# Attention stage: value-plane splitting through a staging tile, ones columns moved to the front of the stationary value tiles, probability-split semaphores kept per parity, output stores spread over steps, and a turn's value products issued inside a projection

A Trainium2 kernel in raw Bass, reviewed for correctness before it was run.

## The reference

~~~python
import numpy as np
import jax
import jax.numpy as jnp
def _softmax(x, axis=-1):
    return jax.nn.softmax(x, axis=axis)
def _gelu(x):
    return jax.nn.gelu(x, approximate=True)
def _silu(x):
    return jax.nn.silu(x)
def _sigmoid(x):
    return jax.nn.sigmoid(x)
def _layernorm(x, axis=-1, eps=1e-05):
    m = jnp.mean(x, axis=axis, keepdims=True)
    v = jnp.var(x, axis=axis, keepdims=True)
    return (x - m) / jnp.sqrt(v + eps)
def _scatter_add(tgt, idx, src, axis=0):
    return tgt.at[idx].add(src)
def _segment_sum(src, seg, n):
    return jax.ops.segment_sum(src, seg, n)
kernel_name = 'mk_recurrent_d1_jaxref_r8_95ae8a'
def setup_inputs(seed: int=0):
    np.random.seed(seed)
    _w = jnp.asarray
    def _L0_attn_setup():
        import jax, jax.numpy as jnp
        import numpy as np
        D_MODEL, N_HEADS, LATENT, ROPE = (512, 128, 64, 64)
        HEAD_DIM = D_MODEL // N_HEADS
        B, S = (2, 128)
        key = jax.random.key(seed)
        ks = jax.random.split(key, 9)
        def w(k, i, o):
            return jax.random.normal(k, (i, o), dtype=jnp.float32) * (1.0 / np.sqrt(i))
        return {'x': jax.random.normal(ks[0], (B, S, D_MODEL), dtype=jnp.float32), 'Wq_down': w(ks[1], D_MODEL, LATENT), 'Wq_up': w(ks[2], LATENT, N_HEADS * HEAD_DIM), 'Wq_rope': w(ks[3], D_MODEL, N_HEADS * ROPE), 'Wkv_down': w(ks[4], D_MODEL, LATENT), 'Wk_up': w(ks[5], LATENT, N_HEADS * HEAD_DIM), 'Wv_up': w(ks[6], LATENT, N_HEADS * HEAD_DIM), 'Wk_rope': w(ks[7], D_MODEL, ROPE), 'Wo': w(ks[8], N_HEADS * HEAD_DIM, D_MODEL)}
    _L0_attn_in = _L0_attn_setup()
    def _L0_ffn_setup():
        import jax, jax.numpy as jnp
        import numpy as np
        LORA_SCALING = 1.0 / 2.0
        def _qlora_linear(x, wq, A, B):
            w = jnp.tile(wq, (1, 4))
            base = x @ w.T
            lora = x @ A.T @ B.T
            return base + lora * LORA_SCALING
        key = jax.random.key(seed)
        ks = jax.random.split(key, 10)
        d, h, r = (512, 1376, 2)
        return {'x': jax.random.normal(ks[0], (16, 1, d), dtype=jnp.float32), 'w1q': jax.random.normal(ks[1], (h, d // 4), dtype=jnp.float32) * 0.02, 'a1': jax.random.normal(ks[2], (r, d), dtype=jnp.float32) * 0.02, 'b1': jax.random.normal(ks[3], (h, r), dtype=jnp.float32) * 0.02, 'w3q': jax.random.normal(ks[4], (h, d // 4), dtype=jnp.float32) * 0.02, 'a3': jax.random.normal(ks[5], (r, d), dtype=jnp.float32) * 0.02, 'b3': jax.random.normal(ks[6], (h, r), dtype=jnp.float32) * 0.02, 'w2q': jax.random.normal(ks[7], (d, h // 4), dtype=jnp.float32) * 0.02, 'a2': jax.random.normal(ks[8], (r, h), dtype=jnp.float32) * 0.02, 'b2': jax.random.normal(ks[9], (d, r), dtype=jnp.float32) * 0.02}
    _L0_ffn_in = _L0_ffn_setup()
    _d = {'L0_attn_x': _L0_attn_in['x'], 'L0_attn_Wq_down': _L0_attn_in['Wq_down'], 'L0_attn_Wq_up': _L0_attn_in['Wq_up'], 'L0_attn_Wq_rope': _L0_attn_in['Wq_rope'], 'L0_attn_Wkv_down': _L0_attn_in['Wkv_down'], 'L0_attn_Wk_up': _L0_attn_in['Wk_up'], 'L0_attn_Wv_up': _L0_attn_in['Wv_up'], 'L0_attn_Wk_rope': _L0_attn_in['Wk_rope'], 'L0_attn_Wo': _L0_attn_in['Wo'], 'L0_ffn_w1q': _L0_ffn_in['w1q'], 'L0_ffn_a1': _L0_ffn_in['a1'], 'L0_ffn_b1': _L0_ffn_in['b1'], 'L0_ffn_w3q': _L0_ffn_in['w3q'], 'L0_ffn_a3': _L0_ffn_in['a3'], 'L0_ffn_b3': _L0_ffn_in['b3'], 'L0_ffn_w2q': _L0_ffn_in['w2q'], 'L0_ffn_a2': _L0_ffn_in['a2'], 'L0_ffn_b2': _L0_ffn_in['b2']}
    _x0 = _d['L0_attn_x']
    _d['L0_attn_x'] = jax.random.normal(jax.random.fold_in(jax.random.key(seed), 1), (8, 256, 512), dtype=_x0.dtype)
    del _x0
    return _d
def reference(L0_attn_x, L0_attn_Wq_down, L0_attn_Wq_up, L0_attn_Wq_rope, L0_attn_Wkv_down, L0_attn_Wk_up, L0_attn_Wv_up, L0_attn_Wk_rope, L0_attn_Wo, L0_ffn_w1q, L0_ffn_a1, L0_ffn_b1, L0_ffn_w3q, L0_ffn_a3, L0_ffn_b3, L0_ffn_w2q, L0_ffn_a2, L0_ffn_b2):
    def _L0_attn_ref(x, Wq_down, Wq_up, Wq_rope, Wkv_down, Wk_up, Wv_up, Wk_rope, Wo):
        import jax, jax.numpy as jnp
        import numpy as np
        D_MODEL, N_HEADS, LATENT, ROPE = (512, 128, 64, 64)
        HEAD_DIM = D_MODEL // N_HEADS
        B, S = (2, 128)
        b, s, _ = x.shape
        c_q = x @ Wq_down
        c_kv = x @ Wkv_down
        q_c = (c_q @ Wq_up).reshape(b, s, N_HEADS, HEAD_DIM)
        q_r = (x @ Wq_rope).reshape(b, s, N_HEADS, ROPE)
        k_c = (c_kv @ Wk_up).reshape(b, s, N_HEADS, HEAD_DIM)
        v_c = (c_kv @ Wv_up).reshape(b, s, N_HEADS, HEAD_DIM)
        k_r = x @ Wk_rope
        scale = jnp.asarray((HEAD_DIM + ROPE) ** 0.5, x.dtype)
        scores = (jnp.einsum('bqhd,bkhd->bhqk', q_c, k_c) + jnp.einsum('bqhd,bkd->bhqk', q_r, k_r)) / scale
        attn = jax.nn.softmax(scores, axis=-1)
        out = jnp.einsum('bhqk,bkhd->bqhd', attn, v_c)
        out = out.reshape(b, s, N_HEADS * HEAD_DIM)
        return out @ Wo
    def _L0_ffn_ref(x, w1q, a1, b1, w3q, a3, b3, w2q, a2, b2):
        import jax, jax.numpy as jnp
        import numpy as np
        LORA_SCALING = 1.0 / 2.0
        def _qlora_linear(x, wq, A, B):
            w = jnp.tile(wq, (1, 4))
            base = x @ w.T
            lora = x @ A.T @ B.T
            return base + lora * LORA_SCALING
        gate = jax.nn.silu(_qlora_linear(x, w1q, a1, b1))
        up = _qlora_linear(x, w3q, a3, b3)
        return _qlora_linear(gate * up, w2q, a2, b2)
    x = L0_attn_x
    xn = _layernorm(x, axis=-1)
    s = _L0_attn_ref(xn, L0_attn_Wq_down, L0_attn_Wq_up, L0_attn_Wq_rope, L0_attn_Wkv_down, L0_attn_Wk_up, L0_attn_Wv_up, L0_attn_Wk_rope, L0_attn_Wo)
    g = _silu(_L0_ffn_ref(xn, L0_ffn_w1q, L0_ffn_a1, L0_ffn_b1, L0_ffn_w3q, L0_ffn_a3, L0_ffn_b3, L0_ffn_w2q, L0_ffn_a2, L0_ffn_b2))
    x = x + s * g
    return x
_drawn_inputs = setup_inputs
def setup_inputs(seed=0):
    import zlib
    import numpy as np
    out = dict(_drawn_inputs(seed))
    spreads = {}
    factors = {}
    for name, (base, spread) in spreads.items():
        noise = np.random.default_rng([zlib.crc32(name.encode()), seed]).standard_normal(out[name].shape)
        drawn = base * np.exp(spread * noise) if base else spread * noise
        out[name] = jnp.asarray(drawn.astype(out[name].dtype))
    for name, factor in factors.items():
        out[name] = (out[name] * factor).astype(out[name].dtype)
    return out
~~~

## The kernel before

This version passed the check below.

Parts that the change does not touch are left out, as marked.

~~~python
import concourse.bass as bass
from concourse import mybir
from contextlib import ExitStack
F32 = mybir.dt.float32
F32R = mybir.dt.float32r
F16 = mybir.dt.float16
BF16 = mybir.dt.bfloat16
ALU = mybir.AluOpType
ACT = mybir.ActivationFunctionType
AX = mybir.AxisListType
B, S, D = 8, 256, 512
T = B * S
H, HD, LAT, ROPE = 128, 4, 64, 64
KD = D // 128
GH, SH = 16, 4
G, NS = H // GH, GH // SH
PH = 2
G2 = H // (PH * NS)
NBP = B // 2
NT = G2 * NBP
SCALE = float(HD + ROPE) ** -0.5
FF = 1376
RANK = 2
FB = FF // 4
FR = [128, 128, FB - 256]
CH = 512
NC = T // CH
NE = 13
NST = 6
EPS = 1e-5
LATE = {1: (8, 9), 2: (10, 11), 3: (12,)}
AT_PROBS, AT_W, AT_P, AT_KC, AT_CIN, AT_SLOTS, AT_KX, AT_A2 = 65536, 98304, 118784, 136192, 152576, 154624, 195584, 210336
SPLIT_FROM = 2 * NS
ROWS = 32
NV, NL = 2 * HD + 2, 6 * HD + 2
SHIFT = 46.0
def region(nc, offset, *tensors):
    ctx = ExitStack()
    with ctx:
        if offset:
            ctx.enter_context(nc.sbuf_tensor(f"below_{tensors[0][0]}", [128, offset // 4], F32))
        return [ctx.enter_context(nc.sbuf_tensor(name, shape, dt)) for name, shape, dt in tensors]
# ... lines 43 to 51 left out
class AttentionSemaphores:
    def __init__(self, sem, ct_lo, w_ready):
# ... lines 54 to 61 left out
        self.mrow_in = [sem(f"mrow_in{i}") for i in range(2)]
def hold(eng, passed, semaphore, value):
    eng.wait_ge(semaphore, value)
    eng.sem_inc(passed, 1)
# ... lines 66 to 68 left out
def load_w(sp, w_stage, wq_rope, g, s, w_staged):
    sp.dma_start(w_stage[:, s % 2, :, :],
                 wq_rope[bass.ds(g // 2, 1), s].rearrange("o p (k a n) -> (o p) k a n", k=KD, a=2)
                 [:, :, bass.ds(g % 2, 1), :].rearrange("p k a n -> p k (a n)")).then_inc(w_staged[s % 2], 16)
def tiles_stored(eng, stored, tiles):
    for i in range(NST):
# ... lines 75 to 77 left out
def load_c(sp, c_dram, c_in, g, bp, c_loaded):
    for a in range(2):
        sp.dma_start(c_in[64 + 32 * a:96 + 32 * a, :],
                     c_dram[a, bass.ds(32 * g, 32), bp * CH:(bp + 1) * CH]).then_inc(c_loaded, 16)
def attn_ffn_layer(nc, x, wq_down, wq_up, wq_rope, wkv_down, wk_up, wv_up, wk_rope, wo,
                   w1qT, a1T, b1T, w3qT, a3T, b3T, w2qT, a2T, b2T, out):
    v_dram = nc.dram_tensor("v_scratch", [T, H * HD], F32, kind="Internal").ap()
    c_dram = nc.dram_tensor("c_scratch", [2, H * HD, T], F32, kind="Internal").ap()
    s_dram = nc.dram_tensor("s_scratch", [128, T], F32, kind="Internal").ap()
    o_dram = nc.dram_tensor("o_scratch", [G2, PH, 2, ROWS, T], F32, kind="Internal").ap()
    r_dram = nc.dram_tensor("r_scratch", [2, H, CH], F32, kind="Internal").ap()
# ... lines 89 to 91 left out
    with top:
        def sb(ctx, name, shape, dt=F32):
            return ctx.enter_context(nc.sbuf_tensor(name, shape, dt))
        def sem(name):
            return top.enter_context(nc.semaphore(name))
# ... lines 97 to 167 left out
def project_inputs(nc, sb, sem, passed, x_tok, wq_down, wkv_down, wk_rope, a1T, a3T, wv_up, wq_up, wk_up, v_dram, c_dram, s_dram,
                   xh, xl, kc, krlh, c_in, ident, w_stage, wh, wl, wq_rope, w_staged, w_hi, w_ready, probs, stage,
                   stored, c_loaded, ct_hi, ct_lo, ct_copy, lora_raw, pre, mk, own, xn_even, xs_sum):
    NTL = CH // 128
# ... lines 172 to 174 left out
    with ctx:
# ... lines 176 to 191 left out
        ev = [ctx.enter_context(nc.psum_tensor(f"ev{i}", [128, 512], F32)) for i in range(4)]
        tp = [ctx.enter_context(nc.psum_tensor(f"tp{i}", [128, 512], F32)) for i in range(2)]
        cp = ctx.enter_context(nc.psum_tensor("cp", [128, CH], F32))
        kp = ctx.enter_context(nc.psum_tensor("kp", [128, CH], F32))
# ... lines 196 to 224 left out
        def wait_tile(eng, u):
            done = sum(by_vector(v) == by_vector(u) for v in range(u + 1))
            eng.wait_ge(dve_tiles if by_vector(u) else act_tiles, done)
        def by_launch(t, a, j):
            return t[:, a, :].rearrange("p (g s j r) -> p g s j r", g=G, s=NS, j=2)[:, :, :, j, :]
# ... lines 230 to 242 left out
        def empty_tile(act, u):
            act.wait_ge(ev_done, u + 1)
            if u >= NST:
                act.wait_ge(stored[u % NST], 16 * (u // NST))
            nc.scalar.activation(stage[:, u % NST, :], ev[u % NE % 4][:, :], ACT.Copy).then_inc(act_tiles, 1)
        def sync(sp, first_content):
            for i in range(NTL):
# ... lines 250 to 328 left out
        def scalar(act):
            def hi_transposed(c, i):
                act.wait_ge(transposed, c * NTL + i + 1)
                nc.scalar.activation(xh[:, :, c * CH + i * 128:c * CH + i * 128 + 128],
                                     tp[i % 2][:, :].rearrange("p (k n) -> p k n", k=KD),
                                     ACT.Copy).then_inc(xh_done, 1)
            def root(c):
                ts = slice(c * NTL, (c + 1) * NTL)
                act.wait_ge(var_ready, c + 1)
                nc.scalar.activation(std[:, ts], var[:, ts], ACT.Sqrt).then_inc(std_ready, 1)
            def chunk(c):
                xs = slice(c * CH, (c + 1) * CH)
                act.wait_ge(c_done, c + 1)
                wait(act, ev_done, c * NE)
                nc.scalar.activation(cs[0:64, 0, :], cp[0:64, :], ACT.Copy).then_inc(c_hi, 1)
                nc.scalar.activation(cs[64:128, 1, :], cp[64:128, :], ACT.Copy).then_inc(c_hi, 1)
                act.wait_ge(pre.kr_done, c + 1)
                nc.scalar.activation(krh[:, xs], kp[0:64, :], ACT.Copy).then_inc(pre.krh_done, 1)
                nc.scalar.activation(lora_raw[:, xs], kp[64:128, :], ACT.Copy).then_inc(pre.lora_raw_done, 1)
                for n in range(NE if c + 1 < NC else LATE[1][0]):
                    u = c * NE + n
# ... lines 350 to 354 left out
            act.wait_ge(small_loaded, 48)
            nc.scalar.activation(wsh[:, :, 0:128], ws[:, :, 0:128], ACT.Copy).then_inc(ws_hi, 1)
            for i in range(NTL):
                hi_transposed(0, i)
                if i == 1:
                    act.wait_ge(a_copied, 6)
                    nc.scalar.activation(wsh[:, :, 128:256], ws[:, :, 128:256], ACT.Copy).then_inc(ws_hi, 1)
            act.wait_ge(up_loaded, 96)
            for a in range(2):
                for j in range(2):
                    nc.scalar.activation(by_group(uph, a, j), by_launch(up_raw, a, j), ACT.Copy).then_inc(up_hi, 1)
            nc.scalar.activation(vh[:, :], up_raw[:, 2, :], ACT.Copy).then_inc(up_hi, 1)
            root(1)
            for c in range(NC):
# ... lines 369 to 371 left out
                if c == 1:
                    act.wait_ge(c_loaded, 32)
                    nc.scalar.activation(kc[64:128, 0:CH], c_in[64:128, :], ACT.Copy).then_inc(ct_hi, 1)
        def vector(dve):
            steps = [0]
            def link(ins):
                steps[0] += 1
                ins.then_inc(dve_step, 1)
                dve.wait_ge(dve_step, steps[0])
            def statistics(c):
                lo, hi = c * NTL, (c + 1) * NTL
# ... lines 383 to 400 left out
            def normalise(c):
                for i in range(NTL):
# ... lines 403 to 406 left out
                    nc.vector.tensor_scalar(xn[c % 2][:, i, :], x_in[:, n, :], mv[:, n, 0:1], rs[:, 3, n:n + 1],
                                            ALU.subtract, ALU.mult).then_inc(pre.xn_ready, 1)
            def lo_transposed(c, i):
                dve.wait_ge(xh_done, c * NTL + i + 1)
                xs = slice(c * CH + i * 128, c * CH + i * 128 + 128)
                nc.vector.tensor_tensor(xl[:, :, xs], tp[i % 2][:, :].rearrange("p (k n) -> p k n", k=KD),
                                        xh[:, :, xs], ALU.subtract).then_inc(xl_done, 1)
            def chunk(c):
                xs = slice(c * CH, (c + 1) * CH)
                dve.wait_ge(c_hi, 2 * c + 1)
                nc.vector.tensor_tensor(cs[64:128, 0, :], cp[0:64, :], cs[0:64, 0, :], ALU.subtract).then_inc(c_lo, 1)
                dve.wait_ge(c_hi, 2 * c + 2)
                nc.vector.tensor_tensor(cs[0:64, 1, :], cp[64:128, :], cs[64:128, 1, :], ALU.subtract).then_inc(c_lo, 1)
                if c + 1 < NC:
                    normalise(c + 1)
                dve.wait_ge(pre.krh_done, c + 1)
                nc.vector.tensor_tensor(krlh[0:64, xs], kp[0:64, :], krh[:, xs], ALU.subtract).then_inc(pre.krl_done, 1)
                for n in range(NE if c + 1 < NC else LATE[1][0]):
                    u = c * NE + n
# ... lines 426 to 458 left out
            for c in range(NC):
                chunk(c)
                if c == 1:
                    dve.wait_ge(ct_hi, 1)
                    nc.vector.tensor_tensor(kc[64:128, 2 * CH:3 * CH], c_in[64:128, :], kc[64:128, 0:CH],
                                            ALU.subtract).then_inc(ct_lo, 1)
        def raise_up(pe, c, n):
            a, i = n // NTL, slice((n % NTL) * 128, (n % NTL) * 128 + 128)
# ... lines 467 to 482 left out
        def tensor(pe):
            def transpose(c, i):
# ... lines 485 to 489 left out
                last.then_inc(transposed, 1)
            def project(c, dst, lo, done):
                xs = slice(c * CH, (c + 1) * CH)
                for k in range(KD):
# ... lines 494 to 497 left out
                for k in range(KD):
                    last = nc.tensor.matmul(dst[:, :], wsl[:, k, lo:lo + 128], xh[:, k, xs],
                                            start=False, stop=(k == KD - 1))
                last.then_inc(done, 1)
            def busy(n):
                for _ in range(n):
# ... lines 504 to 528 left out
def attention(nc, sb, sem, at_sems, passed, xh, xl, kc, krlh, c_in, probs, w_stage, wh, wl, wq_rope, w_staged, w_hi,
              w_ready, ident, unit, pf, pw, v_dram, c_dram, o_dram, stored, c_loaded, ct_hi, ct_lo, ct_copy, pre, store_tile, empty_tile, raise_up):
    KC = 64 + 3 * HD * PH
    STEPS = NBP * NS
    ctx = ExitStack()
    with ctx:
# ... lines 535 to 540 left out
        va1 = sb(ctx, "va1", [128, NS, 2, PH, NV])
        mx = sb(ctx, "mx", [128, 2, 16], F32R)
        mrow = sb(ctx, "mrow", [16, 2, 128], F32R)
        o_sb = sb(ctx, "o_sb", [128, 2, S])
        warm = sb(ctx, "warm", [128, 8])
        vb = sb(ctx, "vb", [128, NS, 4, PH, NL], BF16)
        content = [c[64:128, :].rearrange("p (i n) -> p i n", i=4) for c in (kc, kx)]
        krh = kc[0:64, :]
        st = ctx.enter_context(nc.psum_tensor("st", [128, 2, 2, PH * S], F32))
        sx = ctx.enter_context(nc.psum_tensor("sx", [128, 2, 512], F32))
        pj = ctx.enter_context(nc.psum_tensor("pj", [128, 2 * S], F32))
        ob = ctx.enter_context(nc.psum_tensor("ob", [128, 2, S], F32))
        def bank(k):
# ... lines 554 to 557 left out
        FILLS = 3 * (NS + 1)
# ... lines 559 to 565 left out
        mt_done = sem("mt_done")
        unit_ready = sem("unit_ready")
        mrow_ready = sem("mrow_ready")
        mrow_in = at_sems.mrow_in
        st_done = at_sems.st_done
        exp_done = sem("exp_done")
        hi_done = [sem(f"hi_done{kt}") for kt in range(2)]
        lo_done = [sem(f"lo_done{kt}") for kt in range(2)]
        v_step = sem("v_step")
        v_loaded = sem("v_loaded")
        vx_ready = sem("vx_ready")
        av_done = at_sems.av_done
        o_evac = at_sems.o_evac
        o_stored = at_sems.o_stored
        class At:
            def __init__(self, g, first, last):
                self.g, self.first, self.last = g, first, last
            def live(self, k):
                return (k >= 0 or not self.first) and (k < STEPS or not self.last)
            def step(self, k):
                return self.g * STEPS + k
            def turn(self, k):
                return self.g * NBP + k // NS
            def split(self, k):
                return k < 0 if self.last else k >= SPLIT_FROM or not self.first
            def parts(self, k):
                return self.step(k) - SPLIT_FROM + 1
        def groups(eng, body, head, tail):
            at = At(0, True, False)
            for k in range(STEPS):
                body(at, k)
                head(eng, k)
            with eng.Fori(1, G2 - 1) as g:
# ... lines 599 to 602 left out
            for k in range(STEPS + 7):
                body(at, k)
                tail(eng, k)
        def load_content(sp, at, k, heads=PH):
            s, u, bp = k % NS, at.step(k), (k // NS) % NBP
            c = content[(k // NS) % 2]
# ... lines 609 to 629 left out
        def sync(sp, head, tail):
# ... lines 631 to 648 left out
                             .rearrange("(n p) d -> p n d", p=128)).then_inc(v_loaded, 16)
            def next_content(at, k):
                bp = (k // NS + 1) % NBP
                if at.first and bp:
                    tiles_stored(sp, stored, range(NE * bp, NE * bp + 8))
                load_c(sp, c_dram, c_in, at.g if bp else at.g + 1, bp, c_loaded)
            def store_o(at, k):
                bp = (k // NS) % NBP
                g = at.g if k >= 0 else at.g - 1
                hold(sp, passed, o_evac, at.turn(k) + 1)
                for h in range(2):
                    b = 2 * bp + h
                    for q in range(2):
                        sp.dma_start(o_dram[bass.ds(g, 1), :, q, :, b * S:(b + 1) * S].rearrange("a e p n -> (a e) p n"),
                                     o_sb[64 * h:64 * h + 64, q, :]).then_inc(o_stored, 16)
            def stage_w(g, s, ready):
                hold(sp, passed, w_ready, ready)
                load_w(sp, w_stage, wq_rope, g, s, w_staged)
            def body(at, k):
                if k % 2 and at.live(k - 3) and not (at.last and k > STEPS):
                    max_rows(at, k - 3)
# ... lines 670 to 680 left out
                if at.first:
                    for n in LATE.get(k, ()):
                        store_tile(sp, NC - 1, n)
                if at.last and k > STEPS:
                    if k in (STEPS + 1, STEPS + 6):
                        store_o(at, k - 6 if k == STEPS + 1 else k - 7)
                elif k % NS == 1 and at.live(k - 6):
                    store_o(at, k - 6)
                if not at.last:
                    if k in (1, 2):
                        stage_w(at.g + 1, k - 1, NS * at.g + k + 2)
                    if k in (14, 15):
                        stage_w(at.g + 1, k - 12, NS * at.g + k - 9)
            groups(sp, body, head, tail)
        def gpsimd(pool, head, tail):
# ... lines 696 to 698 left out
            def body(at, k):
                s, u = k % NS, at.step(k)
                if at.live(k) and k < STEPS:
# ... lines 702 to 704 left out
                        pool.wait_ge(k1_filled, k + 3)
                    if s == 2 and at.live(k + 2):
                        if at.live(k - NS):
                            hold(pool, passed, st_done, 2 * u - 6)
                        if at.live(k - 5):
                            if at.split(k - 5):
                                hold(pool, passed, lo_done[0], at.parts(k - 5))
                            else:
                                hold(pool, passed, vx_ready, u - 4)
                        if k == 14 and not at.last:
                            hold(pool, passed, w_ready, NS * at.g + NS + 1)
                        copies(k // NS + 1, at.turn(k) + 1)
                        hold(pool, passed, ct_copy, 2 * at.turn(k) + 4)
                if at.live(k - 4) and k - 4 < STEPS:
                    kk = k - 4
                    if at.split(kk):
                        if s == 1:
                            planes(at, kk - 1)
                    else:
                        whole(at, kk)
                if at.live(k - 4) and at.split(k - 4):
                    hold(pool, passed, exp_done, 2 * u - 7)
                    hold(pool, passed, av_done, u - 7)
                    nc.gpsimd.tensor_copy(pw[:, s, 0, 0], pf[:, 2 * (k % 2)]).then_inc(hi_done[0], 1)
                    hold(pool, passed, hi_done[0], at.parts(k - 4))
                    nc.gpsimd.tensor_tensor(pw[:, s, 0, 1], pf[:, 2 * (k % 2)], pw[:, s, 0, 0],
                                            ALU.subtract).then_inc(lo_done[0], 1)
                if k in (13, 14, 15) and not at.last:
                    refill(at.g + 1, k - 13)
                if k == 0 and not at.first:
                    refill(at.g, 3)
            def whole(at, k):
                s, u = k % NS, at.step(k)
                if at.live(k - NS):
                    hold(pool, passed, av_done, u - 3)
                elif k == 0:
                    pool.wait_ge(vx_filled, FILLS)
                if s == 0:
                    hold(pool, passed, v_loaded, 16 * (at.turn(k) + 1))
                v = [v_it[:, (k // NS) % 2].rearrange("p (h t) (e s r) -> p t h e s r", t=2, e=PH, s=NS)[:, t, :, :, s, :]
                     for t in range(2)]
                lo = HD * (s % 2)
                nc.gpsimd.tensor_copy(va0[:, s, :, :, lo:lo + HD], v[0])
                nc.gpsimd.tensor_copy(va1[:, s, :, :, lo:lo + HD], v[1]).then_inc(vx_ready, 1)
            def planes(at, k):
                first = 8 * (at.turn(k) - SPLIT_FROM // NS)
                hold(pool, passed, v_loaded, 16 * (at.turn(k) + 1))
                hold(pool, passed, av_done, at.step(k))
                left = v_it[:, (k // NS) % 2].rearrange("p n (e a b r) -> p b a n e r", e=PH, a=2, b=2)
                kept = vb[:, :, :, :, :].rearrange("p (a b) n e c -> p b a n e c", b=2)
                for n, at_col in enumerate((0, NV, NV + 2 * HD)):
                    for b in range(2):
                        lo = at_col + HD * b
                        ins = nc.gpsimd.tensor_copy(kept[:, b, :, :, :, lo:lo + HD], left[:, b])
                        ins.then_inc(v_step if n < 2 else vx_ready, 1 if n < 2 else 2)
                    if n < 2:
                        hold(pool, passed, v_step, first + 4 * n + 2)
                        for b in range(2):
                            lo = at_col + HD * b
                            nc.gpsimd.tensor_tensor(left[:, b], left[:, b], kept[:, b, :, :, :, lo:lo + HD],
                                                    ALU.subtract).then_inc(v_step, 1)
                        hold(pool, passed, v_step, first + 4 * n + 4)
            def copies(parity, t):
                c = content[parity % 2]
                hold(pool, passed, ct_hi, t + 1)
                for i in (1, 3):
                    nc.gpsimd.tensor_copy(c[:, i, :], c[:, 0, :]).then_inc(ct_copy, 1)
            def refill(g, s):
                hold(pool, passed, w_hi, g * NS + s + 1)
                nc.gpsimd.tensor_tensor(wl[:, s], w_stage[:, s % 2], wh[:, s], ALU.subtract).then_inc(w_ready, 1)
            stationary = (va0, va1, vb)
            for t in stationary:
                nc.gpsimd.memset(t[:, :, :, :, :], 0.0).then_inc(vx_filled, 1)
            pool.wait_ge(vx_filled, 3)
            for t in stationary:
                for s in range(NS):
                    one = 2 * HD + s % 2
                    nc.gpsimd.memset(t[:, s, :, :, one:one + 1], 1.0).then_inc(vx_filled, 1)
            pool.wait_ge(vx_filled, FILLS)
            pool.wait_ge(pre.kr_done, NC)
            pool.wait_ge(pre.xn_ready, T // 128)
            for s in range(2):
                pads(s)
# ... lines 788 to 791 left out
        def scalar(act, head, tail):
            def content_hi(parity, t):
                act.wait_ge(c_loaded, 32 * (t + 1))
                nc.scalar.activation(content[parity % 2][:, 0, :], c_in[64:128, :], ACT.Copy).then_inc(ct_hi, 1)
            def body(at, k):
                s = k % NS
# ... lines 798 to 803 left out
                if at.live(k - 1) and k <= STEPS:
                    act.wait_ge(proj_done, at.step(k))
                    if at.first and k <= NS:
                        act.wait_ge(slot_zeroed, k)
                    for e in range(PH):
                        nc.scalar.activation(slot1[0:64, (k - 1) % NS, e, :, :],
                                             bank(k - 1)[64 * e:64 * e + 64, :].rearrange("p (a n) -> p a n", a=2),
                                             ACT.Copy).then_inc(qh_done, 1)
                if at.first and k == 1:
                    nc.scalar.activation(warm[:, :], ident[:, 0:8], ACT.Exp)
# ... lines 814 to 816 left out
                if at.first and k == NS:
                    nc.scalar.activation(unit[:, :], ident[:, :], ACT.Copy).then_inc(unit_ready, 1)
                if at.last and s == 0:
                    tail(act, k, True)
# ... lines 821 to 823 left out
                if at.live(k - 4) and k - 4 < STEPS:
                    exponentials(at, k - 4, 0)
                    if ending and k == STEPS + 1:
                        max_row(at, k - 3, sx[0:16, 0, 0:128])
                        p = (k - 3) // 2
                        act.wait_ge(mrow_ready, at.g * (STEPS // 2) + p + 1)
                        act.dma_start(slot1[KC:KC + 1, 2 * (p % 2):2 * (p % 2) + 2, :, :, :].bitcast(F32),
                                      mrow[:, p % 2, :].bitcast(F32)).then_inc(mrow_in[p % 2], 16)
# ... lines 832 to 836 left out
                if s == 0 and at.live(k - 5):
                    act.wait_ge(av_done, at.step(k) - 4)
                    if at.live(k - 5 - NS):
                        act.wait_ge(o_stored, 64 * at.turn(k - 5))
                    nc.scalar.activation(o_sb[:, :, :], ob[:, :, :], ACT.Copy).then_inc(o_evac, 1)
                if k in (13, 14, 15) and not at.last:
                    refill(at.g + 1, k - 13)
                if k == 0 and not at.first:
                    refill(at.g, 3)
            def max_row(at, k, row):
                p = k // 2
                act.wait_ge(mt_done, at.g * (STEPS // 2) + p + 1)
                nc.scalar.activation(mrow[:, p % 2, :], row, ACT.Copy, bias=-SHIFT).then_inc(mrow_ready, 1)
            def exponentials(at, k, kt):
                v = at.step(k)
                if at.split(k):
                    dst = pf[:, 2 * (k % 2) + kt]
                    if at.first and k == SPLIT_FROM:
                        tiles_stored(act, stored, range(NC * NE))
                    if not at.first or k >= SPLIT_FROM + 2:
                        act.wait_ge(lo_done[kt], at.parts(k) - 2)
                else:
                    dst = probs[:, k % NS, kt]
                    if kt == 0 and at.live(k - NS):
                        act.wait_ge(av_done, v - 3)
                act.wait_ge(st_done, 2 * v + kt + 1)
                nc.scalar.activation(dst, st[:, kt], ACT.Exp, scale=SCALE).then_inc(exp_done, 1)
            def rounded(at, k):
                v = at.step(k)
                act.wait_ge(av_done, v - 3)
                act.wait_ge(exp_done, 2 * v + 2)
                nc.scalar.activation(pw[:, k % NS, 1, 0], pf[:, 2 * (k % 2) + 1], ACT.Copy).then_inc(hi_done[1], 1)
            def refill(g, s):
                act.wait_ge(w_staged[s % 2], 32 * g + 16 * (s // 2) + 16)
                nc.scalar.activation(wh[:, s], w_stage[:, s % 2], ACT.Copy).then_inc(w_hi, 1)
            groups(act, body, head, tail)
        def vector(dve, head, tail):
            def content_lo(parity, t):
                c = content[parity % 2]
                dve.wait_ge(ct_hi, t + 1)
                nc.vector.tensor_tensor(c[:, 2, :], c_in[64:128, :], c[:, 0, :], ALU.subtract).then_inc(ct_lo, 1)
            def maxima(at, k, half):
                p, i = (k // 2) % 2, k % 2
                dve.wait_ge(smax_done, 2 * at.step(k) + half + 1)
                lo = 8 * i + 4 * half
                nc.vector.tensor_reduce(mx[:, p, lo:lo + 4], sx[:, :, :].rearrange("p a (b k) -> p (a b) k", b=2),
                                        axis=AX.X, op=ALU.max).then_inc(red_done, 1)
            def body(at, k):
                if at.live(k - 1) and k <= STEPS:
                    s = (k - 1) % NS
                    for e in range(PH):
                        dve.wait_ge(qh_done, 2 * at.step(k) + e - 1)
                        nc.vector.tensor_tensor(slot2[64:128, s, e, :, :],
                                                bank(k - 1)[64 * e:64 * e + 64, :].rearrange("p (a n) -> p a n", a=2),
                                                slot1[0:64, s, e, :, :], ALU.subtract).then_inc(ql_done, 1)
                    if k % NS == 0:
                        if at.first:
                            head(dve, k, True)
                        if at.last:
                            tail(dve, k, True)
                    for half in range(2):
                        maxima(at, k - 1, half)
                if k % NS == (2 if at.first and k < NS else 0) and k < STEPS and at.live(k + NS):
                    content_lo(k // NS + 1, at.turn(k) + 1)
                if at.live(k - 4) and at.split(k - 4):
                    dve.wait_ge(hi_done[1], at.parts(k - 4))
                    nc.vector.tensor_tensor(pw[:, k % NS, 1, 1], pf[:, 2 * (k % 2) + 1], pw[:, k % NS, 1, 0],
                                            ALU.subtract).then_inc(lo_done[1], 1)
            groups(dve, body, head, tail)
        def tensor(pe, head, tail):
            def values(at, k, steps=1):
                s, v = k % NS, at.step(k)
                if steps:
                    pe.wait_ge(exp_done, 2 * (v + steps))
                    pe.wait_ge(vx_ready, v + steps)
                    if at.split(k):
                        for done in lo_done:
                            pe.wait_ge(done, at.parts(k + steps - 1))
                if at.first and k == 0:
                    pe.wait_ge(vx_filled, FILLS)
                if at.last and k == 3 * NS:
                    pe.wait_ge(o_evac, at.turn(k))
                elif s == 0:
                    pe.wait_ge(ql_done, 2 * v + 4 * NS)
# ... lines 921 to 934 left out
            def transpose_maxima(at, k, row):
                pe.wait_ge(red_done, 2 * at.step(k) + 4)
                if k % NS and k < 3 * NS and (k > NS or not at.first):
                    pe.wait_ge(o_evac, at.turn(k))
                if at.first and k == 0:
                    last = nc.tensor.transpose(row, mx[:, 0, :].bitcast(F32), ident[:, :])
# ... lines 941 to 945 left out
            def scores(at, k, kt):
                s, v = k % NS, at.step(k)
                b = 2 * ((k // NS) % NBP)
                if kt == 0:
                    pe.wait_ge(s2_in[s], 16 * (at.turn(k) + 1))
                if kt == 0 and k % 2 == 0:
                    if at.first and k == 0:
                        pe.wait_ge(pre.krl_done, NC)
                        pe.wait_ge(pre.krh_copied, 16 * NC)
                    pe.wait_ge(mrow_in[s // 2], 16 * (at.turn(k) + 1))
                if at.live(k - 1):
                    pe.wait_ge(exp_done, 2 * v - 1 + kt)
# ... lines 958 to 963 left out
            def row_scores(at, k, half):
# ... lines 965 to 967 left out
                if not half:
                    pe.wait_ge(qh_done, 2 * v + 2)
                    pe.wait_ge(ct_in[s], 64 * (at.turn(k) + 1))
                for h in range(2):
                    for qt in range(2):
# ... lines 973 to 976 left out
            def project(at, k):
# ... lines 978 to 981 left out
                if at.first and k == 1:
                    pe.wait_ge(pre.krl_done, NC)
                    pe.wait_ge(pre.lora_raw_done, NC)
                if k % 2 and at.live(k - 3):
                    pe.wait_ge(mrow_ready, at.g * (STEPS // 2) + (k - 1) // 2)
                for c in range(KD):
                    if c == KD - 1 and at.live(k - 1):
                        row_scores(at, k - 1, 1)
                    for n, (w, xx) in enumerate(((wh, xh), (wh, xl), (wl, xh))):
                        last = nc.tensor.matmul(bank(k), w[:, s, c, :], xx[:, c, ts],
                                                start=(c == 0 and n == 0), stop=(c == KD - 1 and n == 2))
                last.then_inc(proj_done, 1)
            def body(at, k):
# ... lines 995 to 1002 left out
                if k % 2 and at.live(k - 3):
                    transpose_maxima(at, k - 3, ob[0:16, 1, 0:128])
                if at.live(k - 4):
                    scores(at, k - 4, 1)
                if at.live(k - 1):
                    row_scores(at, k - 1, 0)
                if k % NS == 0 and at.live(k - 2 * NS):
                    turn(at, k - 2 * NS)
                project(at, k)
            def turn(at, k):
                for i in range(NS):
                    values(at, k + i, 0 if i else NS)
            def drain(at, k):
                if k == STEPS:
# ... lines 1017 to 1035 left out
def finish(nc, sb, at_sems, passed, sem, x_tok, xh, xl, lora, lora_raw, mk, ident, stored, s_dram, o_dram, r_dram, wo, w1qT, b1T, w3qT, b3T,
           w2qT, a2T, b2T, out_tok):
    NR = len(FR)
    NI = CH // 128
    MT = 11
    LR = 4 * RANK + 4
    PIECE = (32, 32, FR[2] - 64)
# ... lines 1043 to 1071 left out
    with banks:
        up1, ap0, ap1, yp0, gp1, up0, gp0, zp = [
            banks.enter_context(nc.psum_tensor(name, [128, CH], F32))
# ... lines 1075 to 1132 left out
        return c == 0
    def ending(c):
        return c == NC - 1
    def projected(k):
        return (G2 - 1) * NBP * NS + k + 1
    def load_den(sp, c):
        sp.dma_start(den1[int(c == 1)][:, :], o_dram[:, :, :, 2 * HD:NV, c * CH:(c + 1) * CH]
                     .rearrange("g e q i t -> (g e q) i t")).then_inc(den_loaded, 16)
    def store_recip(sp, c):
        sp.dma_start(r_dram[c % 2], den1[int(c == 1)][:, :]).then_inc(r_stored, 16)
    def spread_den(sp, c):
        for kt in range(KD):
            sp.dma_start(den[:, kt, :], r_dram[c % 2, 32 * kt:32 * kt + 32, :].unsqueeze(1).broadcast_to([32, HD, CH])
                         ).then_inc(den_spread, 16)
    def load_num(sp, c):
        for kt in range(KD):
            sp.dma_start(num[:, kt, :],
                         o_dram[4 * kt:4 * kt + 4, :, :, 0:2 * HD, c * CH:(c + 1) * CH]
                         .rearrange("g e q r n -> (g e q) r n")).then_inc(num_loaded, 16)
    def num_part(c, n):
        ring = [x_raw_h[:, 3, 3 * CH:], spare_tile[:, :]]
        if c == 0:
            ring += [gt[:, 0, :], gt[:, 1, :]]
        return ring[n % len(ring)], len(ring)
# ... lines 1157 to 1166 left out
    def sync_tail(sp, k):
# ... lines 1168 to 1196 left out
        if k == 11:
            sp.wait_ge(at_sems.ct_lo, NT)
            sp.wait_ge(at_sems.o_stored, 64 * (NT - 3))
            load_den(sp, 0)
        if k == 14:
# ... lines 1202 to 1227 left out
        if k == 17:
            sp.wait_ge(at_sems.mrow_in[1], 16 * NT)
            sp.wait_ge(at_sems.o_stored, 64 * (NT - 2))
            load_den(sp, 1)
            sp.wait_ge(r_stored, 16)
# ... lines 1233 to 1240 left out
    def sync_rest(sp):
# ... lines 1242 to 1272 left out
        sp.wait_ge(at_sems.av_done, NS * NT)
        sp.wait_ge(at_sems.o_stored, 64 * NT)
        for c in range(NC):
            chunk(c)
# ... lines 1277 to 1324 left out
    def weight_o_hi(act, n):
        act.wait_ge(wo_loaded, 16)
        nc.scalar.activation(woh[:, 2 * n:2 * n + 2, :], wo_raw[:, 2 * n:2 * n + 2, :], ACT.Copy).then_inc(wo_hi, 1)
    def act_tail(act, k, waiting=False):
        if waiting:
            if k == 16:
                weight_o_hi(act, 1)
                act.wait_ge(w2_loaded, 16 * NR)
                for r in range(NR):
                    nc.scalar.activation(blocks(w2h[0:FR[r], r, :]), w2_raw[r][0:FR[r]], ACT.Copy).then_inc(w2_hi, 1)
                act.wait_ge(b2_loaded, 16 * 4)
                for landed in at_sems.ct_in:
                    act.wait_ge(landed, 64 * NT)
                nc.scalar.activation(hh[:, 0, :], b2_raw, ACT.Copy, scale=0.5).then_inc(b2_hi, 1)
            return
        if k in (6, 7, 10, 11):
            c = (6, 7, 10, 11).index(k)
            act.wait_ge(s_loaded[c], 16)
            nc.scalar.activation(sh[:, c * CH:(c + 1) * CH], s_raw[:, c * CH:(c + 1) * CH], ACT.Copy).then_inc(sh_done, 1)
        if k in (9, 13, 15):
            i = (9, 13, 15).index(k)
            act.wait_ge(b_loaded, 16 * 10)
            wait(act, b_done, i)
            nc.scalar.activation(b13_hi[:, :], b13_raw[:, 256 * i:256 * i + 256], ACT.Copy, scale=0.5).then_inc(b_hi_done, 1)
        if k in (8, 12):
            w = k // 4 - 2
            act.wait_ge(w13_loaded[w], 48)
            for j in (0, 2):
                nc.scalar.activation(weight(xh, w)[:, j:j + 2, :], weight(x_raw, w)[:, j:j + 2, :],
                                     ACT.Copy).then_inc(w13_hi, 1)
        if k == 15:
            weight_o_hi(act, 0)
# ... lines 1357 to 1661 left out
_INS = ["x", "Wq_down", "Wq_up", "Wq_rope", "Wkv_down", "Wk_up", "Wv_up", "Wk_rope", "Wo"]
_FFN = ["w1q", "a1", "b1", "w3q", "a3", "b3", "w2q", "a2", "b2"]
def kernel(**inputs):
# ... lines 1665 to 1670 left out
    def give(name, a):
        a = _np.ascontiguousarray(a)
        arrays[name] = a
        args[name] = nc.dram_tensor(name, a.shape, _mybir.dt.from_np(a.dtype), kind="ExternalInput").ap()
# ... lines 1675 to 1684 left out
    out = nc.dram_tensor("out_dram", shape, _mybir.dt.float32, kind="ExternalOutput").ap()
# ... lines 1686 to 1693 left out
~~~

## The change

The change puts the two ones columns of `va0`, `va1` and `vb` first, so the three bf16 value planes form one regular block. GpSimd then splits a turn's values in contiguous passes through a staging tile `vt` before it waits for `vb` to be free. The split-probability semaphores become one per key half and step parity, counted in pairs of steps. The four output stores of a turn are spread over three steps, and TensorE issues a turn's value products after two of the four contraction chunks of the projection rather than ahead of it.

~~~diff
--- before.py
+++ after.py
@@ -31,9 +31,9 @@
 LATE = {1: (8, 9), 2: (10, 11), 3: (12,)}
 AT_PROBS, AT_W, AT_P, AT_KC, AT_CIN, AT_SLOTS, AT_KX, AT_A2 = 65536, 98304, 118784, 136192, 152576, 154624, 195584, 210336
 SPLIT_FROM = 2 * NS
 ROWS = 32
-NV, NL = 2 * HD + 2, 6 * HD + 2
+NV, NL = 2 + 2 * HD, 2 + 6 * HD
 SHIFT = 46.0
 def region(nc, offset, *tensors):
     ctx = ExitStack()
     with ctx:
@@ -543,8 +543,9 @@
         mrow = sb(ctx, "mrow", [16, 2, 128], F32R)
         o_sb = sb(ctx, "o_sb", [128, 2, S])
         warm = sb(ctx, "warm", [128, 8])
         vb = sb(ctx, "vb", [128, NS, 4, PH, NL], BF16)
+        vt = sb(ctx, "vt", [128, 3, 4 * PH * NS * HD], BF16)
         content = [c[64:128, :].rearrange("p (i n) -> p i n", i=4) for c in (kc, kx)]
         krh = kc[0:64, :]
         st = ctx.enter_context(nc.psum_tensor("st", [128, 2, 2, PH * S], F32))
         sx = ctx.enter_context(nc.psum_tensor("sx", [128, 2, 512], F32))
@@ -568,10 +569,10 @@
         mrow_ready = sem("mrow_ready")
         mrow_in = at_sems.mrow_in
         st_done = at_sems.st_done
         exp_done = sem("exp_done")
-        hi_done = [sem(f"hi_done{kt}") for kt in range(2)]
-        lo_done = [sem(f"lo_done{kt}") for kt in range(2)]
+        hi_done = [[sem(f"hi_done{kt}{odd}") for odd in range(2)] for kt in range(2)]
+        lo_done = [[sem(f"lo_done{kt}{odd}") for odd in range(2)] for kt in range(2)]
         v_step = sem("v_step")
         v_loaded = sem("v_loaded")
         vx_ready = sem("vx_ready")
         av_done = at_sems.av_done
@@ -587,10 +588,10 @@
             def turn(self, k):
                 return self.g * NBP + k // NS
             def split(self, k):
                 return k < 0 if self.last else k >= SPLIT_FROM or not self.first
-            def parts(self, k):
-                return self.step(k) - SPLIT_FROM + 1
+            def pairs(self, k):
+                return self.g * (STEPS // 2) + (k - SPLIT_FROM) // 2 + 1
         def groups(eng, body, head, tail):
             at = At(0, True, False)
             for k in range(STEPS):
                 body(at, k)
@@ -651,17 +652,16 @@
                 bp = (k // NS + 1) % NBP
                 if at.first and bp:
                     tiles_stored(sp, stored, range(NE * bp, NE * bp + 8))
                 load_c(sp, c_dram, c_in, at.g if bp else at.g + 1, bp, c_loaded)
-            def store_o(at, k):
+            def store_o(at, k, pieces=(0, 1, 2, 3)):
                 bp = (k // NS) % NBP
                 g = at.g if k >= 0 else at.g - 1
                 hold(sp, passed, o_evac, at.turn(k) + 1)
-                for h in range(2):
+                for h, q in ((n // 2, n % 2) for n in pieces):
                     b = 2 * bp + h
-                    for q in range(2):
-                        sp.dma_start(o_dram[bass.ds(g, 1), :, q, :, b * S:(b + 1) * S].rearrange("a e p n -> (a e) p n"),
-                                     o_sb[64 * h:64 * h + 64, q, :]).then_inc(o_stored, 16)
+                    sp.dma_start(o_dram[bass.ds(g, 1), :, q, :, b * S:(b + 1) * S].rearrange("a e p n -> (a e) p n"),
+                                 o_sb[64 * h:64 * h + 64, q, :]).then_inc(o_stored, 16)
             def stage_w(g, s, ready):
                 hold(sp, passed, w_ready, ready)
                 load_w(sp, w_stage, wq_rope, g, s, w_staged)
             def body(at, k):
@@ -683,10 +683,10 @@
                         store_tile(sp, NC - 1, n)
                 if at.last and k > STEPS:
                     if k in (STEPS + 1, STEPS + 6):
                         store_o(at, k - 6 if k == STEPS + 1 else k - 7)
-                elif k % NS == 1 and at.live(k - 6):
-                    store_o(at, k - 6)
+                elif k % NS and at.live(k - k % NS - 5):
+                    store_o(at, k - k % NS - 5, ((), (0,), (1, 2), (3,))[k % NS])
                 if not at.last:
                     if k in (1, 2):
                         stage_w(at.g + 1, k - 1, NS * at.g + k + 2)
                     if k in (14, 15):
@@ -707,9 +707,9 @@
                         if at.live(k - NS):
                             hold(pool, passed, st_done, 2 * u - 6)
                         if at.live(k - 5):
                             if at.split(k - 5):
-                                hold(pool, passed, lo_done[0], at.parts(k - 5))
+                                hold(pool, passed, lo_done[0][1], at.pairs(k - 5))
                             else:
                                 hold(pool, passed, vx_ready, u - 4)
                         if k == 14 and not at.last:
                             hold(pool, passed, w_ready, NS * at.g + NS + 1)
@@ -722,14 +722,15 @@
                             planes(at, kk - 1)
                     else:
                         whole(at, kk)
                 if at.live(k - 4) and at.split(k - 4):
+                    odd, n = k % 2, at.pairs(k - 4)
                     hold(pool, passed, exp_done, 2 * u - 7)
                     hold(pool, passed, av_done, u - 7)
-                    nc.gpsimd.tensor_copy(pw[:, s, 0, 0], pf[:, 2 * (k % 2)]).then_inc(hi_done[0], 1)
-                    hold(pool, passed, hi_done[0], at.parts(k - 4))
-                    nc.gpsimd.tensor_tensor(pw[:, s, 0, 1], pf[:, 2 * (k % 2)], pw[:, s, 0, 0],
-                                            ALU.subtract).then_inc(lo_done[0], 1)
+                    nc.gpsimd.tensor_copy(pw[:, s, 0, 0], pf[:, 2 * odd]).then_inc(hi_done[0][odd], 1)
+                    hold(pool, passed, hi_done[0][odd], n)
+                    nc.gpsimd.tensor_tensor(pw[:, s, 0, 1], pf[:, 2 * odd], pw[:, s, 0, 0],
+                                            ALU.subtract).then_inc(lo_done[0][odd], 1)
                 if k in (13, 14, 15) and not at.last:
                     refill(at.g + 1, k - 13)
                 if k == 0 and not at.first:
                     refill(at.g, 3)
@@ -742,29 +743,29 @@
                 if s == 0:
                     hold(pool, passed, v_loaded, 16 * (at.turn(k) + 1))
                 v = [v_it[:, (k // NS) % 2].rearrange("p (h t) (e s r) -> p t h e s r", t=2, e=PH, s=NS)[:, t, :, :, s, :]
                      for t in range(2)]
-                lo = HD * (s % 2)
+                lo = 2 + HD * (s % 2)
                 nc.gpsimd.tensor_copy(va0[:, s, :, :, lo:lo + HD], v[0])
                 nc.gpsimd.tensor_copy(va1[:, s, :, :, lo:lo + HD], v[1]).then_inc(vx_ready, 1)
             def planes(at, k):
-                first = 8 * (at.turn(k) - SPLIT_FROM // NS)
+                first = 5 * (at.turn(k) - SPLIT_FROM // NS)
                 hold(pool, passed, v_loaded, 16 * (at.turn(k) + 1))
+                left = v_it[:, (k // NS) % 2].rearrange("p n d -> p (n d)")
+                for n in range(3):
+                    nc.gpsimd.tensor_copy(vt[:, n, :], left).then_inc(v_step, 1)
+                    hold(pool, passed, v_step, first + 2 * n + 1)
+                    if n < 2:
+                        nc.gpsimd.tensor_tensor(left, left, vt[:, n, :], ALU.subtract).then_inc(v_step, 1)
+                        hold(pool, passed, v_step, first + 2 * n + 2)
                 hold(pool, passed, av_done, at.step(k))
-                left = v_it[:, (k // NS) % 2].rearrange("p n (e a b r) -> p b a n e r", e=PH, a=2, b=2)
-                kept = vb[:, :, :, :, :].rearrange("p (a b) n e c -> p b a n e c", b=2)
-                for n, at_col in enumerate((0, NV, NV + 2 * HD)):
-                    for b in range(2):
-                        lo = at_col + HD * b
-                        ins = nc.gpsimd.tensor_copy(kept[:, b, :, :, :, lo:lo + HD], left[:, b])
-                        ins.then_inc(v_step if n < 2 else vx_ready, 1 if n < 2 else 2)
-                    if n < 2:
-                        hold(pool, passed, v_step, first + 4 * n + 2)
-                        for b in range(2):
-                            lo = at_col + HD * b
-                            nc.gpsimd.tensor_tensor(left[:, b], left[:, b], kept[:, b, :, :, :, lo:lo + HD],
-                                                    ALU.subtract).then_inc(v_step, 1)
-                        hold(pool, passed, v_step, first + 4 * n + 4)
+                planes_of = vt[:, :, :].rearrange("p l (n e a b r) -> p b l a n e r", e=PH, a=2, b=2, r=HD)
+                kept = vb[:, :, :, :, 2:NL].rearrange("p (a b) n e (l c) -> p b l a n e c", b=2, l=3)
+                for b in range(2):
+                    for n in range(3):
+                        ins = nc.gpsimd.tensor_copy(kept[:, b, n, :, :, :, HD * b:HD * b + HD], planes_of[:, b, n])
+                        if n == 2:
+                            ins.then_inc(vx_ready, 2)
             def copies(parity, t):
                 c = content[parity % 2]
                 hold(pool, passed, ct_hi, t + 1)
                 for i in (1, 3):
@@ -777,9 +778,9 @@
                 nc.gpsimd.memset(t[:, :, :, :, :], 0.0).then_inc(vx_filled, 1)
             pool.wait_ge(vx_filled, 3)
             for t in stationary:
                 for s in range(NS):
-                    one = 2 * HD + s % 2
+                    one = s % 2
                     nc.gpsimd.memset(t[:, s, :, :, one:one + 1], 1.0).then_inc(vx_filled, 1)
             pool.wait_ge(vx_filled, FILLS)
             pool.wait_ge(pre.kr_done, NC)
             pool.wait_ge(pre.xn_ready, T // 128)
@@ -853,9 +854,9 @@
                     dst = pf[:, 2 * (k % 2) + kt]
                     if at.first and k == SPLIT_FROM:
                         tiles_stored(act, stored, range(NC * NE))
                     if not at.first or k >= SPLIT_FROM + 2:
-                        act.wait_ge(lo_done[kt], at.parts(k) - 2)
+                        act.wait_ge(lo_done[kt][k % 2], at.pairs(k) - 1)
                 else:
                     dst = probs[:, k % NS, kt]
                     if kt == 0 and at.live(k - NS):
                         act.wait_ge(av_done, v - 3)
@@ -863,10 +864,11 @@
                 nc.scalar.activation(dst, st[:, kt], ACT.Exp, scale=SCALE).then_inc(exp_done, 1)
             def rounded(at, k):
                 v = at.step(k)
                 act.wait_ge(av_done, v - 3)
+                odd = k % 2
                 act.wait_ge(exp_done, 2 * v + 2)
-                nc.scalar.activation(pw[:, k % NS, 1, 0], pf[:, 2 * (k % 2) + 1], ACT.Copy).then_inc(hi_done[1], 1)
+                nc.scalar.activation(pw[:, k % NS, 1, 0], pf[:, 2 * odd + 1], ACT.Copy).then_inc(hi_done[1][odd], 1)
             def refill(g, s):
                 act.wait_ge(w_staged[s % 2], 32 * g + 16 * (s // 2) + 16)
                 nc.scalar.activation(wh[:, s], w_stage[:, s % 2], ACT.Copy).then_inc(w_hi, 1)
             groups(act, body, head, tail)
@@ -898,21 +900,22 @@
                         maxima(at, k - 1, half)
                 if k % NS == (2 if at.first and k < NS else 0) and k < STEPS and at.live(k + NS):
                     content_lo(k // NS + 1, at.turn(k) + 1)
                 if at.live(k - 4) and at.split(k - 4):
-                    dve.wait_ge(hi_done[1], at.parts(k - 4))
-                    nc.vector.tensor_tensor(pw[:, k % NS, 1, 1], pf[:, 2 * (k % 2) + 1], pw[:, k % NS, 1, 0],
-                                            ALU.subtract).then_inc(lo_done[1], 1)
+                    odd = k % 2
+                    dve.wait_ge(hi_done[1][odd], at.pairs(k - 4))
+                    nc.vector.tensor_tensor(pw[:, k % NS, 1, 1], pf[:, 2 * odd + 1], pw[:, k % NS, 1, 0],
+                                            ALU.subtract).then_inc(lo_done[1][odd], 1)
             groups(dve, body, head, tail)
         def tensor(pe, head, tail):
             def values(at, k, steps=1):
                 s, v = k % NS, at.step(k)
                 if steps:
                     pe.wait_ge(exp_done, 2 * (v + steps))
                     pe.wait_ge(vx_ready, v + steps)
                     if at.split(k):
-                        for done in lo_done:
-                            pe.wait_ge(done, at.parts(k + steps - 1))
+                        for done in lo_done[0] + lo_done[1]:
+                            pe.wait_ge(done, at.pairs(k + steps - 1))
                 if at.first and k == 0:
                     pe.wait_ge(vx_filled, FILLS)
                 if at.last and k == 3 * NS:
                     pe.wait_ge(o_evac, at.turn(k))
@@ -984,8 +987,10 @@
                     pe.wait_ge(pre.lora_raw_done, NC)
                 if k % 2 and at.live(k - 3):
                     pe.wait_ge(mrow_ready, at.g * (STEPS // 2) + (k - 1) // 2)
                 for c in range(KD):
+                    if c == 2 and k % NS == 0 and at.live(k - 2 * NS):
+                        turn(at, k - 2 * NS)
                     if c == KD - 1 and at.live(k - 1):
                         row_scores(at, k - 1, 1)
                     for n, (w, xx) in enumerate(((wh, xh), (wh, xl), (wl, xh))):
                         last = nc.tensor.matmul(bank(k), w[:, s, c, :], xx[:, c, ts],
@@ -1005,10 +1010,8 @@
                 if at.live(k - 4):
                     scores(at, k - 4, 1)
                 if at.live(k - 1):
                     row_scores(at, k - 1, 0)
-                if k % NS == 0 and at.live(k - 2 * NS):
-                    turn(at, k - 2 * NS)
                 project(at, k)
             def turn(at, k):
                 for i in range(NS):
                     values(at, k + i, 0 if i else NS)
@@ -1135,9 +1138,9 @@
         return c == NC - 1
     def projected(k):
         return (G2 - 1) * NBP * NS + k + 1
     def load_den(sp, c):
-        sp.dma_start(den1[int(c == 1)][:, :], o_dram[:, :, :, 2 * HD:NV, c * CH:(c + 1) * CH]
+        sp.dma_start(den1[int(c == 1)][:, :], o_dram[:, :, :, 0:2, c * CH:(c + 1) * CH]
                      .rearrange("g e q i t -> (g e q) i t")).then_inc(den_loaded, 16)
     def store_recip(sp, c):
         sp.dma_start(r_dram[c % 2], den1[int(c == 1)][:, :]).then_inc(r_stored, 16)
     def spread_den(sp, c):
@@ -1146,9 +1149,9 @@
                          ).then_inc(den_spread, 16)
     def load_num(sp, c):
         for kt in range(KD):
             sp.dma_start(num[:, kt, :],
-                         o_dram[4 * kt:4 * kt + 4, :, :, 0:2 * HD, c * CH:(c + 1) * CH]
+                         o_dram[4 * kt:4 * kt + 4, :, :, 2:NV, c * CH:(c + 1) * CH]
                          .rearrange("g e q r n -> (g e q) r n")).then_inc(num_loaded, 16)
     def num_part(c, n):
         ring = [x_raw_h[:, 3, 3 * CH:], spare_tile[:, :]]
         if c == 0:
~~~

## The check

The check is the build for the chip, then a run in the instruction-level simulator with its race detector on. The run must end, and the outputs must be finite and agree with the reference within bounds. The ways it can end:

A. it passes
B. a data race: two accesses to the same memory (SBUF, PSUM or DRAM) that nothing orders, a PSUM bank conflict among them
C. a semaphore race: a wait that different increments can meet, or an increment or clear that is not ordered with a wait and can change what the wait sees
D. deadlock or hang: instructions wait on each other for ever, whether the build finds the cycle, the simulator stops, or the run times out
E. NaN or inf turns up in an output or on the way
F. wrong values: finite, but they differ from the reference by more than the check allows
G. a read of memory that was never written or still holds another tile's data, or an access out of bounds
H. the build refuses the kernel: no space, an operand or instruction that the hardware rules do not allow, or a check of the builder such as low-precision accumulation
I. the chip stops the program with an error

## The review, before the run

**Pair counts.** `pairs(k)` is `g*8 + (k-8)//2 + 1`. Group 0 gives 1 for k=8 and 9, and 4 for k=14 and 15. Group 1 gives 5 for k=0. Group 1's k=-4 and k=-3 give 3, equal to group 0's k=12 and 13. Parity of k-4 equals parity of k, so GpSimd, ScalarE and VectorE index the right semaphore, and each has one incrementing engine.
- `exponentials` waits for `pairs(k) - 1`, which is step k-2, the previous user of that `pf` slot.
- In `values`, k+3 is odd and k+2 is even with the same pair number, so all four waits are exact.
- `lo_done[0][1]` with k-5, where k%4 is 2, is always odd.

**`planes`.** `v_step` gains 2+2+1 = 5 per turn, matching `first = 5 * (...)` and waits at +1 to +5. `vx_ready` still gains 4 per turn, and TensorE waits for `v + 4`. Four of the six `vb` copies carry no increment. They precede the last incrementing copy on the same engine, as `va0` already does in `whole`.
- `vb` is rewritten only after `hold(pool, passed, av_done, at.step(k))`.
- `vt` is rewritten a turn later. The `hi_done[0]` holds in between prove the earlier `vt` reads complete.
- `v_it` is now finished earlier than `vx_ready`, so a reload gated on that or on `av_done` stays safe.
- Shapes: `2:NL` is 24 = 3×8. Both copy operands are [128, 2, 4, 2, 4], the free dims used before.

**Columns.** Ones sit at `s % 2`, and va values at `2 + HD*(s%2)`. Planes occupy 2–9, 10–17 and 18–25. The second and third planes do not move, so readers of rows from NV upward still hold. `load_den` takes 0:2 and `load_num` takes 2:NV, both updated. `FILLS` is still 15.

**`turn` inside `project`.** It runs only for k%4 == 0. The `mrow_ready` wait before odd projections and the `ql_done` wait in `values` suggest that odd projections use `ob` and even ones `pj`. The `pj` accumulation would then be interrupted by writes to another bank, as `row_scores` already does with `sx`.
- `ob` stays guarded: `ql_done` 2v+16 equals 2·step(k), so projection k-1 has been read.
- Chunks 0 and 1 now write `pj` before that wait. `pj` was last read at step k-2. `row_scores(k-1, 0)` reuses all of `sx`, so it must wait for the maxima of step k-2, which follow those `ql` subtractions on VectorE.
- Deadlock: the turn needs exponentials and low parts of step k-5, all from bodies up to k-1, plus the early `ql` of body k. ScalarE's `rounded` and `o_evac`, and GpSimd's `av_done` hold, wait for the turn. Nothing before chunk 2 needs them. `row_scores(..., 1)` comes later, at c == 3.

**Stores.** k%4 = 1, 2, 3 all give base `k - k%NS - 5`, and the pieces cover 0–3 once, still 64 per turn. ScalarE waits `o_stored` 64·turn before overwriting `o_sb`. In the last group, turn 60's final piece is issued in body 11, before tail 11 waits for 64·61. Turn 61's is issued by k=15, before the wait at 17. Turn 62's stores follow an `o_evac` that already waited for turn 61.

**Least trust: where `vt` lands.** It needs 768 bytes and no AT_ offset moved. If the two slots (2×16384) and the small tiles `va0` through `vb` (7200) start at AT_SLOTS, they end 992 bytes below AT_KX, and `vt` leaves 224 bytes. That base is in omitted lines, so an overlap remains possible. Its first write, at k=13 of group 0, follows the `tiles_stored` wait through `exp_done`.

Four extra semaphores should fit. Numerics are the same three-plane split.

Chances: A 82%, B 6%, C 2%, D 3%, E 0.5%, F 3%, G 1%, H 2%, I 0.5%.

Forecast: A

## The result

The version passed the check. It also gave the right result on a Trainium2 chip.

## Why

The version passed with the race detector on and was right on a Trainium2 chip. No earlier failing try is shown, so the account below is from reading, and the runs confirm only the whole.

**Pair counts.** `pairs(k)` is `self.g * (STEPS // 2) + (k - SPLIT_FROM) // 2 + 1`, with 16 steps per group. Group 0 gives 1, 1, 2, 2 for k = 8 to 11. Step 12 of one group and step -4 of the next agree: 8g+3 against 8(g+1)-5. Each `hi_done` and `lo_done` entry gains one per split step of its parity.
- `act.wait_ge(lo_done[kt][k % 2], at.pairs(k) - 1)` therefore names step k-2, the last user of that `pf` half.
- In `values`, k+2 and k+3 share a pair number, so waiting on `lo_done[0] + lo_done[1]` covers the whole turn. Waiting on the even entries only would have left GpSimd's low part of step k+3 with no wait of its own.

**Value planes.** One turn adds 2+2+1 to `v_step`, which is the 5 in `first = 5 * (at.turn(k) - SPLIT_FROM // NS)`. Keeping the old 8 would have asked for values never reached from the second split turn on.
- The early passes touch only `v_it` and `vt`. `vb` is written after `hold(pool, passed, av_done, at.step(k))`, when the preceding turn's products are done.
- Four of the six `vb` copies carry no increment. Each has a later copy behind it on the same engine with `ins.then_inc(vx_ready, 2)`, so the turn still adds 4. The first copy in `whole` relies on the same order.

**Columns.** The planes start at 2, 10 and 18; they used to start at 0, 10 and 18. Only the first plane and the ones moved. The rows to fix were in `load_den` (`0:2`) and `load_num` (`2:NV`), and both changed. Leaving `2 * HD:NV` in `load_den` would have used value sums as denominators, which are finite and wrong.

**The turn inside a projection.** It runs only when k is a multiple of 4. The `mrow_ready` wait before odd projections suggests that these use `ob` and even ones `pj`; `bank` itself is in omitted lines. On that reading the half-finished sum is in `pj` while the products go to `ob`. The Trainium skill's page "PSUM — Partial Sum Buffer" says that a starting matmul clears the accumulation bits of its whole bank over the quadrants it writes. The same interleaving into one bank would have lost chunks 0 and 1 in the quadrants that a starting product writes.
- The first `pj` write no longer follows the `ql_done` wait in `values`. As the review argued, `row_scores(at, k - 1, 0)` is issued before that write and reuses `sx`, all of which each `maxima` reads. It therefore has to wait for the maxima of step k-2, which follow the `ql` subtractions of step k-2 on VectorE. The wait itself is in omitted lines.
- There is no cycle. The turn at step k needs exponentials and low parts up to step k-5, from bodies up to k-1, and the `ql` subtractions at the top of VectorE's body k. VectorE's second `maxima` waits for `row_scores(at, k - 1, 1)`, which TensorE issues at c == 3, after the turn at c == 2. By then VectorE has passed those subtractions.

**Stores.** Steps with k % 4 = 1, 2, 3 share the base `k - k % NS - 5` and issue pieces `(0,), (1, 2), (3,)`. Each turn still adds 64 to `o_stored`. In the last group, turn 60 is fully issued in body 11, and `load_den(sp, 0)` waits for 64·61 in the tail of that step.

**Not settled.** The address of `vt` (768 bytes per partition), the ordering lines of `project`, and the other readers of `o_dram` are in omitted lines. The build and the right outputs show only that no harm came of them.

## On a chip

The chip run here gave the right result, but one result does not show every timing the chip may meet. Two engines touching one PSUM bank and quadrant together is among the races that the check looks for. That such a collision is reported as an error, while one group's start clearing another group's bits gives wrong numbers silently, rests on the skill page on PSUM; no further chip runs are shown.

## The review in hindsight

The forecast was right. What decided it was working the counts through: `pairs` across the group boundary, 5 per turn on `v_step`, 4 on `vx_ready`, 64 on `o_stored`, and then checking that nothing TensorE needs before chunk 2 waits for the turn.

The `pj` step was sound as an inference, but the wait it names, that `row_scores(k-1, 0)` "must wait for the maxima of step k-2", is in omitted lines. That even steps such as k = 2 run no turn would not have replaced it: the omitted lines could wait on those steps alone, and the steps that changed are the multiples of 4. The review also left unsaid why interleaving with another bank is harmless, beyond the comparison with `sx`: the start flag acts on its own bank.

The distrust of where `vt` lands was fair. The estimate of 224 spare bytes depends on an assumed base, which the review said, and the run does not confirm the figure.

## What to carry to other kernels

When one semaphore is split by parity, recompute every wait as a count of that parity's increments, and test it across the boundary between loop groups and at the last step of a batch wait. When columns of a stationary tile move, list every reader of the output rows, including loads from DRAM far away in the code. When matmuls are moved inside another accumulation, check that the two use different PSUM banks, or different quadrants of one bank, and that nothing the moved work waits for comes after it in TensorE's order.
